# Two graph-attention layers followed by a routed mixture-of-experts feed-forward block

A Trainium2 kernel in Tile, and a series of changes to it. Each change is traced through the code, then its result is given.

Each graph-attention layer walks 49 blocks of 64 target nodes. It gathers edge rows by indirect DMA from `G`, forms attention weights on the vector and scalar engines, and accumulates messages by matmul into `Y`. In the second layer the follow-up work of each pair of blocks is cut into closures queued in `bg`: projection in `bg[0]`, residual, statistics and normalisation in `bg[1]`, transposes and router matmuls in `bg[2]`, and routing in `bg[3]`. `some(k, n)` pops these closures between the block stages, so the pop order is the written order of the instructions inside `tc.manual_schedule()`. Tiles share slots by tag: `Y`, `yh`, `yl` and `xb` have two, `xr` three, `x1` five, and `X`, `pt` and `rt` one each. Tile adds the semaphores, and a later phase runs the experts over the token lists.

## The inputs

The reference program's inputs, by name, type and shape:

~~~text
x: float32 [3125, 768]
src: int32 [50000]
dst: int32 [50000]
L0_gnn_W1: float32 [768, 768]
L0_gnn_a_src1: float32 [8, 96]
L0_gnn_a_dst1: float32 [8, 96]
L0_gnn_b1: float32 [768]
L0_gnn_W2: float32 [768, 768]
L0_gnn_a_src2: float32 [1, 768]
L0_gnn_a_dst2: float32 [1, 768]
L0_gnn_b2: float32 [768]
L0_ffn_router_w: float32 [8, 768]
L0_ffn_probe_w: float32 [24, 768]
L0_ffn_router_emb: float32 [8, 24]
L0_ffn_fatigue: float32 [8]
L0_ffn_energy: float32 [8]
L0_ffn_w_fast1: float32 [8, 768, 192]
L0_ffn_w_slow1: float32 [8, 768, 192]
L0_ffn_h_fast1: float32 [8, 768, 192]
L0_ffn_m_gate1: float32 [8]
L0_ffn_b1: float32 [8, 192]
L0_ffn_w_fast2: float32 [8, 192, 768]
L0_ffn_w_slow2: float32 [8, 192, 768]
L0_ffn_h_fast2: float32 [8, 192, 768]
L0_ffn_m_gate2: float32 [8]
L0_ffn_b2: float32 [8, 768]
~~~

## The kernel

This version passes the check below. Parts that the changes do not touch are left out, as marked.

~~~python
import math
from contextlib import ExitStack
import numpy as np
import concourse.bass as bass
import concourse.tile as tile
from concourse import mybir
F32 = mybir.dt.float32
F16 = mybir.dt.float16
BF = mybir.dt.bfloat16
I32 = mybir.dt.int32
AF = mybir.ActivationFunctionType
OP = mybir.AluOpType
AX = mybir.AxisListType
PSUM = bass.MemoryType.PSUM
DRAM = bass.MemoryType.DRAM
N = 3125
C = 768
E = 50000
NT = 25
NP = NT * 128
NB = 49
ET = 9
EC = 391
EP = 51456
LO = [0, 0, 8, 16, 24, 32, 40, 40, 40]
WIN = 24
RW = 16 + 2 * C
GW = RW + 32
H1 = 8
D1 = 96
CAP = ET * 128
MT = 56
PA = 16
MA = 25
W1W = 6 * 2 * 192 + 192
W2W = 4 * C
RR = 41
def constants():
# ... lines 39 to 56 left out
    c32[:, 390 + MT:] = 31 - np.arange(NT)
    return {"c16": c16, "c32": c32}
class K:
    pass
def build(tc, a, upto=99):
    nc = tc.nc
    V, A, T, G, SY = nc.vector, nc.scalar, nc.tensor, nc.gpsimd, nc.sync
    es = ExitStack()
    with es:
        per = es.enter_context(tc.tile_pool(name="per", bufs=1))
        dram = es.enter_context(tc.tile_pool(name="dram", bufs=1, space=DRAM))
        pstack = es.enter_context(ExitStack())
        gnn = pstack.enter_context(tc.tile_pool(name="gnn", bufs=1, side="right"))
        def dtile(name, shape, dt):
            if name in a:
                return a[name]
            return dram.tile(shape, dt, name=name)
        tab1 = dtile("tab1", [NP, RW // 2], I32)
        tab2 = dtile("tab2", [NP, RW // 2], I32)
        c16 = per.tile([128, 448 + ET * WIN + MT], F16)
        SY.dma_start(c16, a["c16"])
        c32 = per.tile([128, 390 + MT + NT], F32)
# ... lines 79 to 89 left out
        NFL = 256
        flg = per.tile([128, 2, NFL], F32)
        V.memset(flg, 0.0)
        nflag = [0, 0]
        def flag(kind=0):
            nflag[kind] += 1
            return flg[:, kind, nflag[kind] - 1:nflag[kind]]
        idx = gnn.tile([128, NB * ET], I32)
        drel = gnn.tile([128, NB * ET], F16)
        alall = gnn.tile([128, NT, 16], F32)
        aldm = gnn.tile([128, NB, 2, 2, 16], F16)
        V.memset(aldm, 0.0)
        ones = per.tile([128, 128], F16)
        V.memset(ones, 1.0)
        w2h = gnn.tile([128, 6, C], F16)
        w2l = gnn.tile([128, 6, C], F16)
        v2 = gnn.tile([96, 8, 4], F16)
        rwh = gnn.tile([128, 6, 2, RR], F16)
        w1d = dram.tile([8, 128, W1W], F16, name="w1d")
        w2d = dram.tile([8, 97, W2W], F16, name="w2d")
        tab3 = dtile("tab3", [NP, C], I32)
        rt = per.tile([128, NT, RR], F32)
        rf = per.tile([128, 6, RR], F32)
        b1c = gnn.tile([96, H1], F32)
        SY.dma_start(b1c, a["b1"].rearrange("(h p) -> p h", h=H1))
        lnb = gnn.tile([128, 1], F32)
# ... lines 116 to 127 left out
        def colmax(pool, pp, out, inp, w):
            ps = pp.tile([16, 128], F32, name="misc")
            T.transpose(ps[:w], inp, idf)
            m = pool.tile([16, 1], F32, name="cm")
            V.tensor_reduce(m[:w], ps[:w], op=OP.max, axis=AX.X)
            ps2 = pp.tile([128, 16], F32, name="misc")
            T.matmul(ps2[:, :w], m[:w].to_broadcast([w, 128]), idf[:w, :w], start=True, stop=True)
            V.tensor_copy(out, ps2[:, :w])
        def route_const(one, tn3, q3):
            def bload(name, shape):
                x = one.tile([128] + shape, F32, name=name)
                t = a[name]
                n = int(np.prod(shape))
                A.dma_start(x.rearrange("p a b -> p (a b)") if len(shape) == 2 else x,
                            bass.AP(tensor=t.tensor, offset=t.offset, ap=[[0, 128], [1, n]]))
                return x
# ... lines 144 to 146 left out
            gn = one.tile([128, 2, 8], F32, name="gn")
# ... lines 148 to 154 left out
        def route_part(one, rt, gn, tn3, q3, oh, gt, i0, i1):
            n = i1 - i0
            def bt(x):
                return x[:, :, None].to_broadcast([128, n, 8])
            def be(x):
                return x[:, None, :].to_broadcast([128, n, 8])
            n2 = one.tile([128, 4, n], F32, name="n2")
            lg = one.tile([128, n, 8], F32, name="lg")
            q = one.tile([128, n, 8], F32, name="q")
            mm_ = one.tile([128, 2, n], F32, name="mm_")
            ci = one.tile([128, n], F32, name="ci")
# ... lines 166 to 202 left out
        def route(one, rt):
            oh = one.tile([128, 2, NT, 8], F32, name="roh")
            gt = one.tile([128, 3, NT], F32, name="rgt")
            tn3 = one.tile([128, 3, NT], F32, name="tn3")
            q3 = one.tile([128, NT, 24], F32, name="q3")
            gn = route_const(one, tn3, q3)
            for _ in route_part(one, rt, gn, tn3, q3, oh, gt, 0, NT):
                pass
            return oh, gt, one.tile([128, NT, 8], F32, name="rq")
        with ExitStack() as p1:
            sb = p1.enter_context(tc.tile_pool(name="p1", bufs=2))
            one = p1.enter_context(tc.tile_pool(name="p1c", bufs=1))
            xs = p1.enter_context(tc.tile_pool(name="p1x", bufs=7))
            pp = p1.enter_context(tc.tile_pool(name="p1p", bufs=1, space=PSUM))
            xt = {}
            def load_x(i):
                xt[i] = xs.tile([128, C], F32, name="xt")
                SY.dma_start(xt[i], a["x"][128 * i:128 * i + 128, :])
            for i in range(5):
                load_x(i)
            w1r = [sb.tile([128, C], F32, name="w1r", bufs=3) for k in range(6)]
            for k in range(6):
                A.dma_start(w1r[k], a["W1"][128 * k:128 * k + 128, :])
            avec = one.tile([128, 2, C], F32)
# ... lines 227 to 229 left out
            edl = one.tile([128, EC + 1, 2], I32)
# ... lines 231 to 233 left out
            mv = one.tile([128, NT, 2], F32)
            rs = one.tile([128, NT], F32)
            tn = one.tile([128, 3, 5], F32)
            def stats(i):
                st = sb.tile([128, 2, 6], F32, name="st")
                V.bn_stats(st[:, 0], xt[i][:, 0:384])
                V.bn_stats(st[:, 1], xt[i][:, 384:768])
                V.bn_aggr(mv[:, i], st)
            def batch(g):
                for i in range(5 * g, 5 * g + 5):
                    stats(i)
                rsqrt(rs[:, 5 * g:5 * g + 5], mv[:, 5 * g:5 * g + 5, 1], tn, 16.0)
            XH, XL, XT = {}, {}, {}
            def norm(i):
                xn = sb.tile([128, C], F32, name="xn")
                V.tensor_scalar(xn, xt[i], mv[:, i, 0:1], rs[:, i:i + 1], op0=OP.subtract, op1=OP.mult)
                XH[i] = sb.tile([128, C], F16, name="xh")
                XL[i] = sb.tile([128, C], F16, name="xl")
                A.activation(XH[i], xn, AF.Copy)
                V.tensor_tensor(XL[i], xn, XH[i], op=OP.subtract)
            def transp(i):
                pt = pp.tile([128, 2, 8, 128], F16, name="pt")
                XT[i] = sb.tile([128, 2, 6, 128], F16, name="xT")
                for hl, s in ((0, XH[i]), (1, XL[i])):
                    for k in range(6):
                        T.transpose(pt[:, hl, k, :], s[:, 128 * k:128 * k + 128], idh)
                A.activation(XT[i], pt[:, :, 0:6, :], AF.Copy)
            w1h = one.tile([128, 6, C + 16], F16)
            w1l = one.tile([128, 6, C + 16], F16)
            vf = one.tile([128, 6, 2, H1], F32)
            def prep_w1(k):
# ... lines 265 to 267 left out
                for j in range(2):
                    tm = sb.tile([128, C], F32, name="tm")
# ... lines 270 to 280 left out
            dstf = one.tile([128, EC + 1], F32)
            cnt = one.tile([128, NB + 1], F32)
            cnth = one.tile([128, NB + 1], F16)
            cjunk = one.tile([128, EC], F16)
            stf = one.tile([128, NB + 1], F32)
            sti = one.tile([128, NB + 1], I32)
            eg = [one.tile([126, 256], I32, name=f"eg{g}") for g in range(4)]
            def counts(b0, b1):
                for b in range(b0, b1):
                    V.tensor_scalar(cjunk, dstf[:, 0:EC], float(64 * b), None, op0=OP.is_lt, op1=OP.add,
                                    accum_out=cnt[:, b:b + 1])
            def starts():
                V.tensor_copy(cnth, cnt)
                ps = pp.tile([128, NB + 1], F32, name="misc")
# ... lines 295 to 297 left out
                d = one.tile([128, NB], F32)
# ... lines 299 to 301 left out
            def run_load(b):
                g, k = divmod(b, 14)
                r = SY.value_load(sti[0:1, b:b + 1], min_val=0, max_val=E)
                SY.dma_start(eg[g][ET * k:ET * k + ET, :],
                             a["ed"][bass.ds(r, CAP), :].rearrange("(t p) c -> t (p c)", t=ET))
            def edges(g):
                w = 126 if g < 3 else 63
                ef = sb.tile([126, 2, 128], F32, name="ef")
                V.tensor_copy(ef[:w], eg[g][:w].rearrange("p (e c) -> p c e", c=2))
                ps = pp.tile([128, 2, 128], F32, name="misc")
# ... lines 312 to 315 left out
                q = sb.tile([128, 4, 126], F32, name="eq")
# ... lines 317 to 326 left out
            a2 = one.tile([128, 2, C], F32, name="avec")
# ... lines 328 to 330 left out
            v2f = one.tile([128, 6, 2], F32)
            v2d = dram.tile([C, 2], F32, name="v2d")
            v2g = one.tile([96, 8, 2], F32)
            def prep_w2(k):
                w = sb.tile([128, C], F32, name="w1r", bufs=3)
# ... lines 336 to 339 left out
                for j in range(2):
                    tm = sb.tile([128, C], F32, name="tm")
                    V.scalar_tensor_tensor(tm, w, 1.0, a2[:, j], op0=OP.mult, op1=OP.mult,
                                           accum_out=v2f[:, k, j:j + 1])
            def prep_v2():
                SY.dma_start(v2d.rearrange("(k p) j -> p k j", p=128), v2f)
                SY.dma_start(v2g, v2d.rearrange("(h p) j -> p h j", p=96))
                A.activation(v2[:, :, 0:2], v2g, AF.Copy, scale=256.0)
                V.scalar_tensor_tensor(v2[:, :, 2:4], v2g, 256.0, v2[:, :, 0:2], op0=OP.mult, op1=OP.subtract)
                V.tensor_reduce(flag()[0:96], v2[:, :, 2:4], op=OP.add, axis=AX.XY)
            mgb = one.tile([128, 2, 8], F32)
# ... lines 351 to 353 left out
            def moe1(e):
                r = [sb.tile([128, 6, 192], F32, name=f"r{j}", bufs=1) for j in range(3)]
# ... lines 356 to 359 left out
                o = sb.tile([128, 6, 2, 192], F16, name="o1", bufs=1)
# ... lines 361 to 364 left out
            def moe2(e):
                r = [sb.tile([128, 2, C], F32, name=f"s{j}", bufs=1) for j in range(3)]
# ... lines 367 to 372 left out
                o = sb.tile([97, 2, 2, C], F16, name="o2", bufs=1)
# ... lines 374 to 377 left out
            def moe_bias():
                bt = one.tile([64, 8, 192], F32)
# ... lines 380 to 382 left out
                bh = one.tile([64, 8, 192], F16)
                br = one.tile([128, 8, 192], F16)
# ... lines 385 to 390 left out
            def router_w():
                rw = one.tile([64, C], F32)
# ... lines 393 to 395 left out
                pw = one.tile([24, C], F32)
                SY.dma_start(pw, a["probe_w"])
                em = one.tile([8, 24], F32)
                SY.dma_start(em, a["router_emb"])
                q = one.tile([8, 24], F32)
                n2 = one.tile([8, 4], F32)
# ... lines 402 to 408 left out
                ps = pp.tile([128, 6, 64], F32, name="misc")
                T.transpose(ps[0:24, 0, 0:8], q, idf[0:8, 0:8])
                et = one.tile([24, 8], F32)
                V.tensor_copy(et, ps[0:24, 0, 0:8])
                for c0 in (0, 384):
                    ps = pp.tile([128, 384], F32, name="misc")
                    T.matmul(ps[0:8], et, pw[:, c0:c0 + 384], start=True, stop=True)
                    V.tensor_copy(rw[32:40, c0:c0 + 384], ps[0:8])
                ps = pp.tile([128, 6, 64], F32, name="misc")
# ... lines 418 to 423 left out
            def mm(i):
                ph = pp.tile([128, 1024], F32, name="ph", bufs=2)
# ... lines 426 to 433 left out
                tb = sb.tile([128, RW], F16, name="tb")
# ... lines 435 to 475 left out
            mx = one.tile([128, 16], F32)
# ... lines 477 to 479 left out
            M1 = one.tile([128, 16], F32)
            colmax(one, pp, M1, mx, 16)
            sp = one.tile([128, 8], F32)
# ... lines 483 to 485 left out
            alm = one.tile([128, NT, 16], F32)
            almh = one.tile([128, 2, NT, 16], F16)
# ... lines 488 to 507 left out
        gp = gstack.enter_context(tc.tile_pool(name="gp", bufs=1))
        mid = gstack.enter_context(tc.tile_pool(name="mid", bufs=1))
        big = gp.tile([128, 8 * (W1W + W2W)], F16, name="big")
        GB = []
# ... lines 512 to 517 left out
        roh = mid.tile([128, 2, NT, 8], F32)
        rgt = mid.tile([128, 3, NT], F32)
        rse = mid.tile([128, 8], F32)
        RD = []
        for j in range(2):
            r = mid.tile([128, 3, 2, H1], BF, name=f"rd{j}")
# ... lines 524 to 526 left out
        def layer(lp, pp, tab, H, aldm, smm, epi, bg=None, last=None):
            OH, OT, EE, AL, S = {}, {}, {}, {}, {}
            NCH = 2 * H
            for x in later:
                x.clear()
            def gather(b, t):
                G.indirect_dma_start(out=GB[b % 3][:, t, 0:RW].bitcast(I32), out_offset=None, in_=tab,
                                     in_offset=bass.IndirectOffsetOnAxis(ap=idx[:, ET * b + t:ET * b + t + 1], axis=0))
            def oh(b):
                OH[b] = lp.tile([128, ET + 1, 64], F16, name="oh", bufs=4)
                V.tensor_tensor(OH[b][:, :ET], iota64[:, None, :].to_broadcast([128, ET, 64]),
                                drel[:, ET * b:ET * b + ET, None].to_broadcast([128, ET, 64]), op=OP.is_equal)
                V.memset(OH[b][:, ET], 0.0)
            def tr(b):
                pt = pp.tile([128, 5, 128], F16, name="pt")
                for j in range(5):
                    T.transpose(pt[:, j, :], OH[b][:, 2 * j:2 * j + 2, :], idh)
                OT[b] = lp.tile([128, 5, 128], F16, name="oT", bufs=3)
                A.activation(OT[b], pt, AF.Copy)
            def ex(b):
                EE[b] = pp.tile([128, 512], F32, name="erz", bufs=2)
                e = EE[b][:, 0:10 * NCH].rearrange("p (j q n) -> p j (q n)", j=5, q=2)
                for j in range(5):
                    for hl in range(2):
                        T.matmul(e[:, j, :], OT[b][:, j, :], aldm[:, b, hl].rearrange("p q n -> p (q n)"),
                                 start=(hl == 0), stop=(hl == 1))
            def wt1(b):
                e = EE[b][:, 0:10 * NCH].rearrange("p (t n) -> p t n", n=NCH)[:, 0:ET]
                g = GB[b % 3][:, :, 0:2 * H].bitcast(F32)
                wk = AL[b] = K()
                u = lp.tile([128, ET, H], F32, name="u")
                V.tensor_tensor(u, e[:, :, 0:H], g, op=OP.add)
                V.scalar_tensor_tensor(u, u, 0.2, u, op0=OP.mult, op1=OP.max)
                V.tensor_tensor(u, u, e[:, :, H:], op=OP.subtract)
                wk.w = lp.tile([128, ET, H], F32, name="w")
                A.activation(wk.w, u, AF.Exp, bias=lnb, scale=2.0 ** -6)
                wk.mk = lp.tile([128, ET, WIN], mybir.dt.int16, name="mk")
                V.tensor_tensor(wk.mk, iwin, drel[:, ET * b:ET * b + ET, None].to_broadcast([128, ET, WIN]),
                                op=OP.is_equal)
                V.tensor_scalar(wk.w, wk.w, 2.0 ** 15, None, op0=OP.min)
                wk.h = lp.tile([128, 2, ET, H], F16, name="wh")
                A.activation(wk.h[:, 0], wk.w, AF.Copy)
                V.tensor_scalar(wk.mk, wk.mk, -1.0, None, op0=OP.mult)
                V.tensor_tensor(wk.h[:, 1], wk.w, wk.h[:, 0], op=OP.subtract)
            def zz(b):
                z = EE[b][:, 400:400 + H]
                wk = AL[b]
                for t in range(ET):
                    for hl in range(2):
                        T.matmul(z, OH[b][:, t:t + 2, :].rearrange("p t d -> p (t d)"), wk.h[:, hl, t, :],
                                 start=(t == 0 and hl == 0), stop=(t == ET - 1 and hl == 1))
            def wt2(b):
                z = EE[b][0:64, 400:400 + H]
                zc = lp.tile([64, H], F32, name="zc")
# ... lines 581 to 589 left out
            def rr(b):
                r = EE[b][:, 320:320 + 10 * H].rearrange("p (j q n) -> p j q n", j=5, q=2)
                for j in range(5):
                    for s in range(3):
                        T.matmul(r[:, j], OT[b][:, j, :], RD[b % 2][:, s, :, 0:H], start=(s == 0), stop=(s == 2))
            def wt3(b):
                r = EE[b][:, 320:320 + 10 * H].rearrange("p (t n) -> p t n", n=H)[:, 0:ET]
                wk = AL[b]
                wk.al = lp.tile([128, ET, H], F32, name="al")
                V.scalar_tensor_tensor(wk.al, wk.w, 2.0 ** 14, r, op0=OP.mult, op1=OP.mult)
                wk.ap = lp.tile([128, ET, 2, H, 2], F16, name="ap")
                A.activation(wk.ap[:, :, 0], wk.al[:, :, :, None].to_broadcast([128, ET, H, 2]), AF.Copy)
            def wt4(b):
# ... lines 603 to 605 left out
                S[b] = lp.tile([128, ET, 2, H, WIN], F16, name="S")
# ... lines 607 to 611 left out
            with tc.manual_schedule():
# ... lines 613 to 615 left out
                for it in range(-3, NB + 2 if bg else -3):
                    on = lambda d: 0 <= it + d < NB
                    def some(k, n):
                        while bg[k] and n > 0:
                            bg[k].pop(0)()
                            n -= 1
                    if on(1):
                        wt1(it + 1)
                    if it == NB:
                        last()
                    if on(-1):
                        epi(it - 1)
                    if on(0):
                        for t in range(0, 4):
                            smm(it, t, S[it])
                            if on(3):
                                gather(it + 3, t)
                    some(2, 1)
                    if on(1):
                        zz(it + 1)
                    if on(3):
                        oh(it + 3)
                    some(0, 1)
                    some(2, 1)
                    if on(1):
                        wt2(it + 1)
                        rr(it + 1)
                    if on(0):
                        for t in range(4, ET):
                            smm(it, t, S[it])
                            if on(3):
                                gather(it + 3, t)
                    some(1, 1)
                    if on(1):
                        wt3(it + 1)
                        wt4(it + 1)
                    some(1, 4)
                    some(3, 3)
                    if on(2):
                        ex(it + 2)
                    if on(3):
                        tr(it + 3)
                while bg and any(bg):
                    for k in range(4):
                        some(k, 1)
                for it in range(-3, -3 if bg else NB + 4):
                    on = lambda d: 0 <= it + d < NB
                    steps = epi(it - 1) if on(-1) else [lambda: None] * 5
                    todo = [list(x) for x in later]
                    for x in later:
                        x.clear()
                    def step(n):
                        for f in todo[n]:
                            f()
                        steps[n]()
# ... lines 671 to 707 left out
        al2 = mid.tile([128, NT, 2], F32)
        with ExitStack() as l1:
            lp = l1.enter_context(tc.tile_pool(name="l1", bufs=2))
            pp = l1.enter_context(tc.tile_pool(name="l1p", bufs=1, space=PSUM))
            Y, VH, VL = {}, {}, {}
            def smm1(b, t, S):
                if t == 0:
                    Y[b] = pp.tile([128, H1, 2, 64], F32, name="Y", bufs=2)
# ... lines 716 to 722 left out
            def epi1(b):
# ... lines 724 to 726 left out
                def s0():
                    q.a = lp.tile([96, H1, 64], F32, name="ea")
                    for h in range(H1):
                        A.activation(q.a[:, h], y[0:96, h, 0], AF.Identity, bias=b1c[:, h:h + 1], scale=2.0 ** -20)
                def s1():
                    V.scalar_tensor_tensor(q.a, y[0:96, :, 1], 2.0 ** -20, q.a, op0=OP.mult, op1=OP.add)
                    q.e = lp.tile([96, H1, 64], F32, name="ee")
                    A.activation(q.e, q.a, AF.Exp)
                def s2():
                    V.tensor_scalar(q.a, q.a, 0.0, -1.0, op0=OP.max, op1=OP.add)
                def s3():
                    V.scalar_tensor_tensor(q.a, q.e, 1.0, q.a, op0=OP.min, op1=OP.add)
                    if par == 0:
                        VH[i] = lp.tile([96, H1, 128], F16, name="vh")
                        VL[i] = lp.tile([96, H1, 128], F16, name="vl")
# ... lines 742 to 748 left out
                def s4():
                    if par == 0 and b < NB - 1:
                        return
                    tb = lp.tile([128, RW], F16, name="tb2")
                    pq = {}
                    def half(hl, v):
                        pq[hl] = pp.tile([128, 1024], F16, name="pq")
                        for h in range(H1):
                            T.transpose(pq[hl][:, D1 * h:D1 * h + D1], v[:, h, :], idh[0:96, 0:96])
                        A.activation(tb[:, 16 + C * hl:16 + C * hl + C], pq[hl][:, 0:C], AF.Copy)
# ... lines 759 to 765 left out
                    def fin():
                        pa = pq[1][:, C:C + 4].bitcast(F32)
                        V.tensor_scalar(al2[:, i], pa, 2.0 ** -8, None, op0=OP.mult)
                        V.tensor_copy(tb[:, 0:4].bitcast(F32), al2[:, i])
                        V.memset(tb[:, 4:16], 0.0)
                        SY.dma_start(tab2[128 * i:128 * i + 128, :], tb.bitcast(I32))
# ... lines 772 to 775 left out
            layer(lp, pp, tab1, H1, aldm, smm1, epi1)
        def drive(gen, bg):
            def run():
                try:
                    bg[next(gen)].append(run)
                except StopIteration:
                    pass
            return run
        LS = []
        for ph in range(2):
            m = (MA, MT - MA)[ph]
            q = K()
            q.idm = mid.tile([128, m], I32, name=f"idm{ph}")
            q.idg = mid.tile([128, m], I32, name=f"idg{ph}")
            q.gs = mid.tile([128, m], F32, name=f"gs{ph}")
            q.ei = mid.tile([128, m], I32, name=f"ei{ph}")
            LS.append(q)
        def lists(one, bank, ph):
            n, m, L = (PA, NT)[ph], (MA, MT - MA)[ph], LS[ph]
            valid = c32[:, 389:390]
            def be(x):
                return x[:, None, :].to_broadcast([128, n, 8])
# ... lines 798 to 800 left out
            val = one.tile([128, n, 2, 4], F16, name="val")
# ... lines 802 to 806 left out
            cnt = one.tile([128, n, 8], F16, name="cnt")
# ... lines 808 to 814 left out
            tot = one.tile([128, 3, n + 1, 8], F32, name="tot")
            pos = one.tile([128, n, 8], F32, name="pos")
# ... lines 817 to 829 left out
            ti = one.tile([128, 8], I32, name="ti")
            tf = one.tile([128, 3, 9], F32, name="tf")
# ... lines 832 to 851 left out
            lim = one.tile([128, 8], F32, name="lim")
            V.tensor_scalar(lim, rse, 128.0, None, op0=OP.mult)
            yield 3
            q = one.tile([128, n, 8], F32, name="q")
# ... lines 856 to 860 left out
            sl = one.tile([128, n, 2], F32, name="sl")
            sli = one.tile([128, n, 2], I32, name="sli")
            sl2 = one.tile([128, n, 2], I32, name="sl2")
            slp = one.tile([128, n * 2], F16, name="slp")
            slt = one.tile([128, n * 2], F16, name="slt")
# ... lines 866 to 868 left out
            if ph:
                q2 = one.tile([128, 2], F32, name="q2")
# ... lines 871 to 879 left out
            em = one.tile([128, m], F32, name="em")
# ... lines 881 to 885 left out
            ac = one.tile([128, 4, m], F32, name="ac")
            nn = 2 * n
            SG = 8
            vx = val.rearrange("p i k v -> p (i k) v")
            for n0 in range(0, nn, SG):
                w = min(SG, nn - n0)
                op_ = one.tile([128, SG, 128], F16, name="op")
                oe = one.tile([128, SG, m], F16, name="oe")
                om = one.tile([128, SG, 4, m], F16, name="om")
# ... lines 895 to 911 left out
            R = NP if ph else 128 * PA
# ... lines 913 to 918 left out
        alm2 = mid.tile([128, NB, 2, 2, 2], F16)
        V.memset(alm2, 0.0)
        with ExitStack() as l2:
            one = l2.enter_context(tc.tile_pool(name="l2c", bufs=1))
            pp = l2.enter_context(tc.tile_pool(name="l2q", bufs=1, space=PSUM))
            mx = one.tile([128, 2], F32)
            M2 = one.tile([128, 2], F32)
# ... lines 926 to 931 left out
            alm = one.tile([128, NT, 2], F32)
            almh = one.tile([128, 2, NT, 2], F16)
# ... lines 934 to 945 left out
        with ExitStack() as l2:
            lp = l2.enter_context(tc.tile_pool(name="l2", bufs=2))
            one = l2.enter_context(tc.tile_pool(name="l2d", bufs=1))
            pp = l2.enter_context(tc.tile_pool(name="l2p", bufs=1, space=PSUM))
            b2b = one.tile([128, C], F32)
            t = a["b2"]
            A.dma_start(b2b, bass.AP(tensor=t.tensor, offset=t.offset, ap=[[0, 128], [1, C]]))
            tn2 = one.tile([128, 3, 5], F32)
            mv2 = one.tile([128, NT, 2], F32)
            rs2 = one.tile([128, NT], F32)
            nm2 = one.tile([128, NT], F32)
            Y, YH, YL, XB = {}, {}, {}, {}
            def smm2(b, t, S):
                if t == 0:
                    Y[b] = pp.tile([128, 6, 64], F32, name="Y", bufs=2)
                y, g, lo = Y[b], GB[b % 3], LO[t]
                for k in range(6):
                    c = 16 + 128 * k
                    for j, (cc, hl) in enumerate(((c, 0), (c, 1), (c + C, 0))):
                        T.matmul(y[:, k, lo:lo + WIN], g[:, t, cc:cc + 128], S[:, t, hl, 0, :],
                                 start=(t == 0 and k == 0 and j == 0), stop=(t == ET - 1 and j == 2),
                                 skip_group_check=True)
            bg = [[], [], [], []]
            LG = 3
            Q = {}
            def pair(i):
                q = Q[i] = K()
                def w2mm(k0):
                    if k0 == 0:
                        q.ps = pp.tile([128, 1024], F32, name="X")
                    for k in range(k0, k0 + 3):
                        for j, (y, w) in enumerate(((YH[i], w2h), (YH[i], w2l), (YL[i], w2h))):
                            for n0, n1 in ((0, 512), (512, C)):
                                T.matmul(q.ps[:, n0:n1], y[:, k, :], w[:, k, n0:n1], start=(k == 0 and j == 0),
                                         stop=(k == 5 and j == 2))
                    if k0 == 3:
                        bg[1].append(x1)
                def x1():
                    q.x = lp.tile([128, C], F32, name="x1", bufs=LG + 2)
                    V.scalar_tensor_tensor(q.x, q.ps[:, 0:C], 2.0 ** -14, XB.pop(i), op0=OP.mult, op1=OP.add)
                    SY.dma_start(out[128 * i:128 * i + 128, :], q.x)
                    bg[1].append(stats)
                def stats():
                    st = lp.tile([128, 2, 6], F32, name="st")
                    V.bn_stats(st[:, 0], q.x[:, 0:384])
                    V.bn_stats(st[:, 1], q.x[:, 384:768])
                    V.bn_aggr(mv2[:, i], st)
                    if (i % LG == LG - 1 and i < 21) or i in (22, 23, 24):
                        g = i // LG * LG if i < 23 else i
                        rsqrt(rs2[:, g:i + 1], mv2[:, g:i + 1, 1], tn2, 16.0)
                        V.scalar_tensor_tensor(nm2[:, g:i + 1], mv2[:, g:i + 1, 0], -1.0, rs2[:, g:i + 1],
                                               op0=OP.mult, op1=OP.mult)
                        for j in range(g, i + 1):
                            bg[1].append(Q[j].ln)
                            bg[1].append(Q[j].lo)
                def ln():
                    q.n = lp.tile([128, C], F32, name="xn")
                    A.activation(q.n, q.x, AF.Identity, scale=rs2[:, i:i + 1], bias=nm2[:, i:i + 1])
                    q.t = lp.tile([128, 2 * C], F16, name="xr", bufs=3)
                    A.activation(q.t[:, 0:C], q.n, AF.Copy)
                def lo():
                    V.tensor_tensor(q.t[:, C:], q.n, q.t[:, 0:C], op=OP.subtract)
                    SY.dma_start(tab3[128 * i:128 * i + 128, :], q.t.bitcast(I32))
                    q.T = lp.tile([128, 12, 128], F16, name="xT")
                    bg[2].append(lambda: tr(0))
                    bg[2].append(lambda: tr(6))
                    bg[2].append(rtr)
                q.ln, q.lo = ln, lo
                def tr(k0):
                    pt = pp.tile([128, 6, 128], F16, name="pt")
                    for k in range(6):
                        T.transpose(pt[:, k, :], q.t[:, 128 * (k0 + k):128 * (k0 + k) + 128], idh)
                    A.activation(q.T[:, k0:k0 + 6], pt, AF.Copy)
                def rtr():
                    r = pp.tile([128, 512], F32, name="rt")
                    for k in range(6):
                        for j, (xl, hl) in enumerate(((0, 0), (0, 1), (6, 0))):
                            T.matmul(r[:, 0:RR], q.T[:, k + xl, :], rwh[:, k, hl], start=(k == 0 and j == 0),
                                     stop=(k == 5 and j == 2))
                    A.activation(rt[:, i], r[:, 0:RR], AF.Copy)
                    if i == PA - 1:
                        bg[3].append(drive(first(), bg))
                bg[0].append(lambda: w2mm(0))
                bg[0].append(lambda: w2mm(3))
            def epi2(b):
                y = Y.pop(b)
                i, par = divmod(b, 2)
                s = slice(64 * par, 64 * par + 64)
                if par == 0:
                    YH[i] = lp.tile([128, 6, 128], F16, name="yh")
                    YL[i] = lp.tile([128, 6, 128], F16, name="yl")
                    XB[i] = lp.tile([128, C], F32, name="xb")
                    SY.dma_start(XB[i], a["x"][128 * i:128 * i + 128, :])
                    if b == NB - 1:
                        V.memset(YH[i], 0.0)
                        V.memset(YL[i], 0.0)
                A.activation(YH[i][:, :, s], y, AF.Copy, scale=2.0 ** -14)
                def lo():
                    V.scalar_tensor_tensor(YL[i][:, :, s], y, 2.0 ** -14, YH[i][:, :, s], op0=OP.mult,
                                           op1=OP.subtract, accum_out=flag())
                    if par == 0:
                        bg[1].append(lambda: V.tensor_tensor(XB[i], XB[i], b2b, op=OP.add))
                    if par == 1 or b == NB - 1:
                        pair(i)
                bg[1].insert(0, lo)
            q3 = one.tile([128, NT, 24], F32)
            tn3 = one.tile([128, 3, NT], F32)
            gn = route_const(mid, tn3, q3)
            def first():
                yield from route_part(one, rt, gn, tn3, q3, roh, rgt, 0, PA)
                yield from lists(one, lambda: pp.tile([128, 512], F32, name="rt"), 0)
            def last():
                for e, w in [(0, 1), (5, 2), (6, 2), (7, 2)] + [(e, 1) for e in range(1, 8)] + [(e, 2) for e in range(5)]:
                    if w == 1:
                        A.dma_start(w1s[:, e], w1d[e])
                    else:
                        A.dma_start(w2s[:, e], w2d[e])
            layer(lp, pp, tab2, 1, alm2, smm2, epi2, bg, last)
        if "d_rt" in a:
            SY.dma_start(a["d_rt"], rt)
# ... lines 1066 to 1068 left out
        if upto == 2:
            return
        if upto == 3:
            return
        pstack.close()
        with ExitStack() as m:
            one = m.enter_context(tc.tile_pool(name="moc", bufs=1))
            sb = m.enter_context(tc.tile_pool(name="mo", bufs=2))
            pp = m.enter_context(tc.tile_pool(name="mop", bufs=1, space=PSUM))
            on16 = one.tile([128, 128], F16)
# ... lines 1079 to 1082 left out
            for j in range(2):
                h = one.tile([97, 2, 2, 128], F16, name=f"HT{j}")
                G.memset(h, 0.0)
                G.memset(h[96:97, 0, 0], 64.0)
                HT.append(h)
            for j in range(3):
                h = one.tile([128, W1W + 32], F16, name=f"S1{j}")
                G.memset(h[:, W1W:], 0.0)
                S1.append(h)
            yp = pp.tile([128, 2, C], F32, name="yp")
            q3 = one.tile([128, NT, 24], F32)
            tn3 = one.tile([128, 3, NT], F32)
            XG, S2, XT2 = {}, {}, {}
            def lst(t):
                return (LS[0], t, 128 * PA) if t < MA else (LS[1], t - MA, NP)
            def gather(t):
                L, u, R = lst(t)
                XG[t] = sb.tile([128, 2 * C], F16, name="xg", bufs=7)
                G.indirect_dma_start(out=XG[t].bitcast(I32), out_offset=None, in_=tab3[0:R],
                                     in_offset=bass.IndirectOffsetOnAxis(ap=L.idg[:, u:u + 1], axis=0))
            def stage(t):
                L, u, R = lst(t)
                S2[t] = sb.tile([97, W2W], F16, name="s2", bufs=4)
                r = V.value_load(L.ei[0:1, u:u + 1], min_val=0, max_val=7)
                V.tensor_copy(S1[t % 3][:, 0:W1W], w1s[:, bass.ds(r, 1), :].rearrange("p a b -> p (a b)"))
                V.tensor_copy(S2[t], w2s[:, bass.ds(r, 1), :].rearrange("p a b -> p (a b)"))
            def tr(t):
                pt = pp.tile([128, 16, 128], F16, name="pt")
                xg = XG.pop(t)
                for k in range(12):
                    T.transpose(pt[:, k + (2 if k > 5 else 0), :], xg[:, 128 * k:128 * k + 128], idh)
                XT2[t] = sb.tile([128, 12, 128], F16, name="xT")
                A.activation(XT2[t][:, 0:6], pt[:, 0:6], AF.Copy)
                A.activation(XT2[t][:, 6:12], pt[:, 8:14], AF.Copy)
            def mm1(t):
                hp = pp.tile([128, 2, 256], F32, name="hp", bufs=2)
# ... lines 1119 to 1127 left out
                rl = sb.tile([96, 2, 128], F32, name="rl")
                A.activation(rl, hp[0:96, :, 0:128], AF.Relu, scale=2.0 ** -9)
                hq = sb.tile([96, 2, 128], F32, name="hq")
# ... lines 1131 to 1135 left out
            def mm2(t):
# ... lines 1137 to 1145 left out
                ys = sb.tile([128, C], F32, name="ys", bufs=4)
# ... lines 1147 to 1149 left out
            def second():
                yield from route_part(one, rt, gn, tn3, q3, roh, rgt, PA, NT)
                yield from lists(one, lambda: pp.tile([128, 512], F32, name="rt"), 1)
# ... lines 1153 to 1157 left out
                    def more(n):
                        for _ in range(n):
                            for k in (2, 3):
                                if bg[k]:
                                    bg[k].pop(0)()
                                    break
# ... lines 1164 to 1178 left out
        bad = per.tile([128, 1], I32)
        with ExitStack() as m:
            one = m.enter_context(tc.tile_pool(name="fl", bufs=1))
            pp = m.enter_context(tc.tile_pool(name="flp", bufs=1, space=PSUM))
            k = one.tile([128, NFL], F32)
            V.tensor_scalar(k, flg[:, 0], -1e30, None, op0=OP.is_gt)
            V.scalar_tensor_tensor(k, flg[:, 0], 1e30, k, op0=OP.is_lt, op1=OP.mult)
            b2 = one.tile([128, 3], F32)
# ... lines 1187 to 1190 left out
            bh = one.tile([128, 1], F16)
            V.tensor_tensor(bh, b2[:, 0:1], b2[:, 1:2], op=OP.add)
            ps = pp.tile([128, 1], F32)
# ... lines 1194 to 1198 left out
def slow(tc, a, dram, c16, c32, rf, route, rsqrt):
    nc = tc.nc
    V, A, T, G, SY = nc.vector, nc.scalar, nc.tensor, nc.gpsimd, nc.sync
# ... lines 1202 to 1204 left out
    sh = dram.tile([NP, C + 8], F32, name="sh")
    sd = dram.tile([NP, 8], F32, name="sd")
    sv = dram.tile([NP, C], F32, name="sv")
    sx = dram.tile([NP, C], F32, name="sx")
    sn = dram.tile([NP, C], F32, name="sn")
    sr = dram.tile([NP, RR], F32, name="sr")
    sg = dram.tile([NP, 8], F32, name="sg")
    def bcast(pool, name, n):
        x = pool.tile([128, n], F32, name="bc_" + name)
        t = a[name]
        SY.dma_start(x, bass.AP(tensor=t.tensor, offset=t.offset, ap=[[0, 128], [1, n]]))
        return x
    def norm(sb, x, scale):
        st = sb.tile([128, 2, 6], F32, name="st")
        V.bn_stats(st[:, 0], x[:, 0:384])
        V.bn_stats(st[:, 1], x[:, 384:768])
        mv = sb.tile([128, 2], F32, name="mv")
        V.bn_aggr(mv, st)
        tn = sb.tile([128, 3, 1], F32, name="tn")
        rs = sb.tile([128, 1], F32, name="rs")
        rsqrt(rs, mv[:, 1:2], tn, scale)
        n = sb.tile([128, C], F32, name="n")
        V.tensor_scalar(n, x, mv[:, 0:1], rs, op0=OP.subtract, op1=OP.mult)
        return n
    def transposed(sb, pp, x):
        pt = pp.tile([128, 8, 128], F32, name="pt")
        for k in range(6):
            T.transpose(pt[:, k], x[:, 128 * k:128 * k + 128], idf)
        xT = sb.tile([128, 6, 128], F32, name="xT")
        V.tensor_copy(xT, pt[:, 0:6])
        return xT
    def project(src, W, As, Ad, H, ln):
        with ExitStack() as m:
            one = m.enter_context(tc.tile_pool(name="so", bufs=1))
            sb = m.enter_context(tc.tile_pool(name="ss", bufs=1))
            pp = m.enter_context(tc.tile_pool(name="sp", bufs=1, space=PSUM))
            w = one.tile([128, 6, C], F32)
            SY.dma_start(w, a[W].rearrange("(k p) c -> p k c", p=128))
            av = [bcast(one, As, C), bcast(one, Ad, C)]
            with tc.For_i(0, NT, 1) as i:
                x = sb.tile([128, C], F32, name="x")
# ... lines 1246 to 1248 left out
                ph = pp.tile([128, 1024], F32, name="ph")
# ... lines 1250 to 1252 left out
                h = sb.tile([128, C + 8], F32, name="h")
                V.memset(h[:, C:], 0.0)
                V.tensor_copy(h[:, 0:C], ph[:, 0:C])
                d = sb.tile([128, 8], F32, name="d")
                V.memset(d, 0.0)
                t = sb.tile([128, C], F32, name="t")
# ... lines 1259 to 1263 left out
    def gat(H, bias, last):
        D = C // H
        with ExitStack() as m:
            one = m.enter_context(tc.tile_pool(name="so", bufs=1))
            sb = m.enter_context(tc.tile_pool(name="ss", bufs=1))
            pp = m.enter_context(tc.tile_pool(name="sp", bufs=1, space=PSUM))
            bi = bcast(one, bias, C)
            off = one.tile([128, 1], F32)
            V.memset(off, -128.0)
            acc = one.tile([128, C + 8], F32)
            mx = one.tile([128, 8], F32)
            with tc.For_i(0, NT, 1) as b:
# ... lines 1276 to 1278 left out
                with tc.For_i(0, EC, 1) as t:
                    ed = sb.tile([128, 2], I32, name="ed")
                    SY.dma_start(ed, a["ed"][bass.ds(t * 128, 128), :])
                    df = sb.tile([128, 4], F32, name="df")
                    V.tensor_copy(df[:, 0:1], ed[:, 1:2])
                    V.tensor_scalar(df[:, 1:2], df[:, 0:1], float(NP - 1), None, op0=OP.min)
                    ix = sb.tile([128, 2, 1], I32, name="ix")
                    V.tensor_copy(ix[:, 0], ed[:, 0:1])
                    V.tensor_copy(ix[:, 1], df[:, 1:2])
                    g = sb.tile([128, C + 8], F32, name="g")
                    G.indirect_dma_start(out=g, out_offset=None, in_=sh,
                                         in_offset=bass.IndirectOffsetOnAxis(ap=ix[:, 0], axis=0))
                    dd = sb.tile([128, 8], F32, name="dd")
                    G.indirect_dma_start(out=dd, out_offset=None, in_=sd,
                                         in_offset=bass.IndirectOffsetOnAxis(ap=ix[:, 1], axis=0))
                    e = sb.tile([128, H], F32, name="e")
# ... lines 1295 to 1299 left out
                    O = sb.tile([128, 128], F32, name="O")
                    V.tensor_scalar(O, iota128, df[:, 1:2], None, op0=OP.is_equal)
                    Bm = sb.tile([128, 128], F32, name="Bm")
                    V.tensor_scalar(Bm, O, -1.0, 1e30, op0=OP.add, op1=OP.mult)
                    mn = sb.tile([128, 2, H], F32, name="mn")
                    tm = sb.tile([128, 128], F32, name="tm")
                    for h in range(H):
                        V.scalar_tensor_tensor(tm, O, e[:, h:h + 1], Bm, op0=OP.mult, op1=OP.add)
                        pm = pp.tile([128, 128], F32, name="pm")
# ... lines 1309 to 1314 left out
                    pm = pp.tile([128, 128], F32, name="pm")
                    T.transpose(pm, O, idf)
                    OT = sb.tile([128, 128], F32, name="OT")
                    V.tensor_copy(OT, pm)
                    pe = pp.tile([128, H], F32, name="pe")
                    T.matmul(pe, OT, mn[:, 0], start=True, stop=True)
                    w = sb.tile([128, H], F32, name="w")
# ... lines 1322 to 1325 left out
                    gw = sb.tile([128, H, D], F32, name="gw")
# ... lines 1327 to 1329 left out
                    ps = pp.tile([128, 1024], F32, name="ps")
                    pz = pp.tile([128, H], F32, name="pz")
# ... lines 1332 to 1339 left out
                z = sb.tile([128, H], F32, name="z")
                V.tensor_scalar(z, acc[:, C:C + H], 1e-16, None, op0=OP.add)
                V.reciprocal(z, z)
                r = sb.tile([128, C], F32, name="r")
# ... lines 1344 to 1346 left out
                if not last:
                    ee = sb.tile([128, C], F32, name="ee")
# ... lines 1349 to 1352 left out
                else:
                    x = sb.tile([128, C], F32, name="ee")
# ... lines 1355 to 1361 left out
    with ExitStack() as m:
        one = m.enter_context(tc.tile_pool(name="so", bufs=1))
        sb = m.enter_context(tc.tile_pool(name="ss", bufs=1))
        pp = m.enter_context(tc.tile_pool(name="sp", bufs=1, space=PSUM))
        rf256 = one.tile([128, 6, RR], F32)
        V.tensor_scalar(rf256, rf, 256.0, None, op0=OP.mult)
        with tc.For_i(0, NT, 1) as i:
            x = sb.tile([128, C], F32, name="x")
# ... lines 1370 to 1373 left out
            pr = pp.tile([128, RR], F32, name="pr")
            for k in range(6):
                T.matmul(pr, xT[:, k], rf256[:, k], start=(k == 0), stop=(k == 5))
            r = sb.tile([128, RR], F32, name="rr")
            V.tensor_copy(r, pr)
            SY.dma_start(sr[bass.ds(i * 128, 128), :], r)
        rt = one.tile([128, NT, RR], F32)
        SY.dma_start(rt, sr.rearrange("(i p) c -> p i c", p=128))
        oh, gt, q = route(one, rt)
        ge = one.tile([128, NT, 8], F32)
# ... lines 1384 to 1387 left out
    with ExitStack() as m:
        one = m.enter_context(tc.tile_pool(name="so", bufs=1))
        sb = m.enter_context(tc.tile_pool(name="ss", bufs=1))
        pp = m.enter_context(tc.tile_pool(name="sp", bufs=1, space=PSUM))
        w1 = one.tile([128, 8, 6, 192], F32)
        w2 = one.tile([96, 8, 2, C], F32)
        mg = [bcast(one, "m_gate1", 8), bcast(one, "m_gate2", 8)]
        bb1 = one.tile([96, 8, 2], F32)
        SY.dma_start(bb1, a["fb1"].rearrange("e (k p) -> p e k", p=96))
        for w, p, sfx, g in ((w1, 128, "1", mg[0]), (w2, 96, "2", mg[1])):
            for e in range(8):
                r = sb.tile([128, 1536], F32, name="raw")
# ... lines 1400 to 1406 left out
        with tc.For_i(0, NT, 1) as i:
            acc = sb.tile([128, C], F32, name="acc")
            SY.dma_start(acc, sx[bass.ds(i * 128, 128), :])
            n = sb.tile([128, C], F32, name="n")
            SY.dma_start(n, sn[bass.ds(i * 128, 128), :])
            ge = sb.tile([128, 8], F32, name="ge")
# ... lines 1413 to 1415 left out
            for e in range(8):
                hp = pp.tile([96, 2, 256], F32, name="hp")
# ... lines 1418 to 1420 left out
                h = sb.tile([96, 2, 128], F32, name="hh")
# ... lines 1422 to 1424 left out
                yp = pp.tile([128, 1024], F32, name="yp")
# ... lines 1426 to 1428 left out
                yb = sb.tile([128, C], F32, name="yb")
# ... lines 1430 to 1434 left out
_GNN = ["W1", "a_src1", "a_dst1", "b1", "W2", "a_src2", "a_dst2", "b2"]
_FFN = {"router_w": "router_w", "probe_w": "probe_w", "router_emb": "router_emb", "fatigue": "fatigue",
# ... lines 1437 to 1455 left out
def kernel(**inputs):
# ... lines 1457 to 1460 left out
    for n, v in layout(inputs).items():
        arrays["in_" + n] = v
        aps[n] = nc.dram_tensor("in_" + n, v.shape, mybir.dt.from_np(v.dtype), kind="ExternalInput").ap()
    aps["out"] = nc.dram_tensor("out_0", (NP, C), F32, kind="ExternalOutput").ap()
# ... lines 1465 to 1469 left out
~~~

## The check

Each version is built for the chip and then run in the instruction-level simulator with its race detector on. The run must end, and the outputs must be finite and agree with the reference within bounds. A version can fail by a data race (a PSUM bank conflict among them), a semaphore race, a deadlock, NaN or inf, wrong values, a read of memory that it has not written, or a refusal by the build. The simulator fills memory that was never written with NaN and refuses most reads of bytes that still belong to an earlier tile. Tile gives a tile its slot at its first write; tiles of one tag take their slots in the order in which the code first writes them, while other ready work may be reordered; a deadlock over slots is found when the kernel is built.

## Change 1, to the kernel above

~~~diff
--- before.py
+++ after.py
@@ -30,8 +30,8 @@
 D1 = 96
 CAP = ET * 128
 MT = 56
-PA = 16
-MA = 25
+PA = 15
+MA = -(-(256 * PA - 8 * 127) // 128)
 W1W = 6 * 2 * 192 + 192
 W2W = 4 * C
 RR = 41
@@ -656,8 +656,9 @@
                     if on(3):
                         tr(it + 3)
                 while bg and any(bg):
-                    for k in range(4):
-                        some(k, 1)
+                    for k in (0, 0, 1, 1, 1, 2, 3):
+                        if bg[k]:
+                            bg[k].pop(0)()
                 for it in range(-3, -3 if bg else NB + 4):
                     on = lambda d: 0 <= it + d < NB
                     steps = epi(it - 1) if on(-1) else [lambda: None] * 5
~~~

The change moves one token block from the first routing pass to the second, derives `MA` from `PA`, and drains `bg` after the loop in a weighted order. Two things are to be checked: whether any expert split of the first `PA` blocks fills all `MA` tiles that `lists` emits, and whether the new pop order frees the `X`, `xr` and `pt` slots before each next first write.

`roh` holds two one-hot rows per token, so 15 blocks give 256 * 15 = 3840 expert entries. Each of eight experts can leave at most 127 entries outside full tiles of 128, so at least 3840 - 1016 = 2824 lie in full tiles. 2824 / 128 is 22.06 and a tile count is whole, so every split fills 23. The new `MA` is 23, and `MT - MA` leaves 33. `if i == PA - 1` fires at pair 14, which ends the group 12 to 14, behind the earlier `rtr` calls in the FIFO `bg[2]`.

`w2mm(0)` of pair 23 is popped at `it == 49` and `w2mm(3)` at 50, where `bg[1]` then runs its `x1`, `stats`, `ln` and `lo`. Iteration 50 also pops the second `tr` of pair 21, so the drain starts with only 22 and 23 in `xr`. Round one pops both `w2mm` calls of 24, behind the `x1` of 23 that read `X`, then `x1`, `stats` and `ln` of 24, which takes 21's slot. Every `tr` writes its copy out of `pt` directly behind its transposes, so the next `tr` finds that slot released.

Verdict: it passes the check.

Result: the version passed the check.

## Change 2, on top of change 1

~~~diff
--- before.py
+++ after.py
@@ -616,6 +616,10 @@
                 for it in range(-3, NB + 2 if bg else -3):
                     on = lambda d: 0 <= it + d < NB
                     def some(k, n):
+                        if it in (NB - 2, NB - 1):
+                            if k != 1:
+                                return
+                            n = 1
                         while bg[k] and n > 0:
                             bg[k].pop(0)()
                             n -= 1
@@ -623,6 +627,10 @@
                         wt1(it + 1)
                     if it == NB:
                         last()
+                        while bg[0] or bg[1]:
+                            some(0, 2)
+                            some(1, 1)
+                            some(2, 3)
                     if on(-1):
                         epi(it - 1)
                     if on(0):
@@ -656,7 +664,7 @@
                     if on(3):
                         tr(it + 3)
                 while bg and any(bg):
-                    for k in (0, 0, 1, 1, 1, 2, 3):
+                    for k in range(4):
                         if bg[k]:
                             bg[k].pop(0)()
                 for it in range(-3, -3 if bg else NB + 4):
@@ -1058,9 +1066,9 @@
             def last():
                 for e, w in [(0, 1), (5, 2), (6, 2), (7, 2)] + [(e, 1) for e in range(1, 8)] + [(e, 2) for e in range(5)]:
                     if w == 1:
-                        A.dma_start(w1s[:, e], w1d[e])
+                        G.dma_start(w1s[:, e], w1d[e])
                     else:
-                        A.dma_start(w2s[:, e], w2d[e])
+                        G.dma_start(w2s[:, e], w2d[e])
             layer(lp, pp, tab2, 1, alm2, smm2, epi2, bg, last)
         if "d_rt" in a:
             SY.dma_start(a["d_rt"], rt)
~~~

The change throttles `some` in two late iterations, empties `bg[0]` and `bg[1]` before the last `epi`, restores round-robin draining, and issues `last`'s loads from `G`. Two things are to be checked: whether `YH`, `YL` and `XB` slots are free at each first write despite the postponed `w2mm` calls, and whether each `x1` precedes the next pair's first write of `X` in the inner drain.

`w2mm(3)` and `x1` of pair 21 are popped at `it == 46`, so the first writes of pair 23 at 47 find 21's slots in `YH`, `YL` and `XB` released. Iterations 47 and 48 pop nothing from `bg[0]`, but they open no further pair. Pair 24 is opened by `epi2(48)` at 49, below the new loop, which has by then issued every `w2mm` and `x1` of 22 and 23.

Round one of that loop pops `w2mm(0)` and `w2mm(3)` of 22, then `x1` of 22, the only item in `bg[1]`. Round two writes `X` for 23 behind that read, and round three pops `x1` of 23. `some(2, 3)` clears the `tr` calls left from pairs 19 and 20 in the first two rounds, while `ln` of 21 comes in round four, so `xr` has slots.

Pair 24 alone reaches the final drain, with `w2mm(3)` popped ahead of its `x1`. The loads on `G` follow the last gather, written at 45.

Verdict: it passes the check.

Result: the version passed the check.

## Change 3, on top of change 2

~~~diff
--- before.py
+++ after.py
@@ -629,8 +629,8 @@
                         last()
                         while bg[0] or bg[1]:
                             some(0, 2)
-                            some(1, 1)
-                            some(2, 3)
+                            while bg[1]:
+                                some(1, 1)
                     if on(-1):
                         epi(it - 1)
                     if on(0):
@@ -664,7 +664,7 @@
                     if on(3):
                         tr(it + 3)
                 while bg and any(bg):
-                    for k in range(4):
+                    for k in (0, 0, 1, 1, 1, 2, 3):
                         if bg[k]:
                             bg[k].pop(0)()
                 for it in range(-3, -3 if bg else NB + 4):
~~~

The change keeps the late throttle, empties `bg[1]` after each two `bg[0]` pops at `it == NB` without popping `bg[2]`, and weights the final drain. Two things are to be checked: whether every `ln` in that inner loop gets an `xr` slot without waiting on a `tr` still queued in `bg[2]`, and whether the final drain's order frees `X` and `pt` in time.

Two pops of `bg[2]` at `it == 45` and two at 46 take both `tr` of pair 18, its `rtr` and the first `tr` of 19. The throttle takes none at 47 and 48. At 49 `xr` thus has one free slot, and pairs 19 and 20 hold two. Round one of the loop pops both `w2mm` of 22, and `while bg[1]` runs on through `ln` and `lo` of 21 and 22. Round two reaches `ln` of 23.

`ln` of 21 takes the free slot. The second `tr` of 19 is written below the loop, but its transposes run on `T` and find `pt` free, so 22 gets 19's slot. Pairs 20, 21 and 22 now hold all three. `ln` of 23 needs 20's slot; the `tr` of 20 must first write `pt`; its one slot waits for the copy into `q.T` of 19 on `A`; that copy is written behind `ln` of 23, and `tc.manual_schedule()` keeps the written order. The circle is closed.

The final drain lies behind this point; it has only pair 24's `X` left to read.

Verdict: it deadlocks.

Result: the version deadlocked.

~~~text
DeadlockException: Deadlock detected!
Tile xr_33427 (needed by I-33428, InstActivation from kernel.py::1014) is waiting for a slot of tag 'xr' (without tag= or offset=, a tile's tag is its name) of pool 'l2' (bufs=3); all of that tag's slots are held by xr_32525, xr_33355, xr_33362.
If the tiles on a line above must be live at the same time, raise bufs= for their tag or give some of them another tag.
  line 1474, in kernel: with tile.TileContext(nc) as tc:
~~~

## Change 4, to the kernel above

~~~diff
--- before.py
+++ after.py
@@ -616,6 +616,10 @@
                 for it in range(-3, NB + 2 if bg else -3):
                     on = lambda d: 0 <= it + d < NB
                     def some(k, n):
+                        if it in (NB - 2, NB - 1):
+                            if k != 1:
+                                return
+                            n = 1
                         while bg[k] and n > 0:
                             bg[k].pop(0)()
                             n -= 1
~~~

The change makes `some` skip every queue but `bg[1]`, one pop per call, when `it` is `NB - 2` or `NB - 1`. Two things are to be checked: whether the `XB` slot that `epi2(NB - 1)` loads can be released by an `x1` that does not wait on it, and whether its `YH` and `YL` slots can be freed by `w2mm` calls that do not depend on its own writes.

`it == 46` pops `w2mm(3)` of pair 21, which leaves the two calls of 22 in `bg[0]`. Iterations 47 and 48 pop none, and `lo` of block 47 appends the two of 23. `epi2(48)` at 49 therefore finds both `xb` slots held by 22 and 23. `x1` of 22 is appended only by `w2mm(3)` of 22 at 50, and on `V` it stands behind `V.memset(YH[i], 0.0)` of pair 24.

That memset needs a `yh` slot, and 22 and 23 hold both. Until it runs, `A` stops at the activation that writes the same `YH[24]`. On `T` the written order after `epi2(48)` is: second `tr` of 19, left over by the throttle; `w2mm(0)` of 22; `rtr` of 19; first `tr` of 20; `w2mm(3)` of 22. `rtr` of 19 reads the `q.T` that the `tr` copies on `A`, behind the stopped activation.

So `w2mm(3)` of 22 waits for `A`, `A` for the memset, and the memset for `w2mm(3)` of 22 to release `YH[22]`. `x1` of 22 never frees `XB[22]`.

Verdict: it deadlocks.

Result: the version deadlocked.

~~~text
DeadlockException: Deadlock detected!
Tile xb_33270 (needed by I-33271, InstDMACopy from kernel.py::1042) is waiting for a slot of tag 'xb' (without tag= or offset=, a tile's tag is its name) of pool 'l2' (bufs=2); all of that tag's slots are held by xb_32226, xb_32871.
Tile yh_33268 (needed by I-33272, InstMemset from kernel.py::1044) is waiting for a slot of tag 'yh' (without tag= or offset=, a tile's tag is its name) of pool 'l2' (bufs=2); all of that tag's slots are held by yh_32224, yh_32869.
If the tiles on a line above must be live at the same time, raise bufs= for their tag or give some of them another tag.
  line 1469, in kernel: with tile.TileContext(nc) as tc:
~~~

## Change 5, on top of change 1

~~~diff
--- before.py
+++ after.py
@@ -616,6 +616,10 @@
                 for it in range(-3, NB + 2 if bg else -3):
                     on = lambda d: 0 <= it + d < NB
                     def some(k, n):
+                        if k != 1 and it > NB - 4:
+                            return
+                        if k == 1 and it > NB - 4:
+                            n = min(n, 1)
                         while bg[k] and n > 0:
                             bg[k].pop(0)()
                             n -= 1
@@ -656,7 +660,7 @@
                     if on(3):
                         tr(it + 3)
                 while bg and any(bg):
-                    for k in (0, 0, 1, 1, 1, 2, 3):
+                    for k in range(4):
                         if bg[k]:
                             bg[k].pop(0)()
                 for it in range(-3, -3 if bg else NB + 4):
~~~

The change limits `some`, from `it == NB - 3` to the loop's end, to single pops of `bg[1]`, and makes the final drain take one item per queue per round. Two things are to be checked: whether `epi2` can first write `YH` and `YL` while earlier `w2mm` reads remain queued, and whether the final drain runs each `x1` before the next `w2mm(0)` needs `X`.

`w2mm(0)` of pair 21 is popped at `it == 45`. From 46 to 50 `some(0, 1)` returns at once, so `w2mm(3)` of 21, which reads `YH[21]` and `YL[21]` for `k` 3 to 5, is written only in the final drain. At 47 `epi2(46)` opens pair 23 while 21 and 22 hold both slots of `yh` and of `xb`. The activation into `YH[23]` stops `A`, and the load of `XB[23]` waits for `x1` of 21, which only `w2mm(3)` of 21 appends.

`T` cannot reach that `w2mm(3)`. Before it in written order stands `smm2(48, 0)`, which first writes `Y[48]`. The two `Y` slots are held by blocks 46 and 47, and `Y[46]` is read by exactly the stopped activation. So `YH[23]` waits for `w2mm(3)` of 21, that call for `Y[48]` on `T`, and `Y[48]` for the activation that writes `YH[23]`.

The final drain is never reached; with one `bg[1]` pop per round it would also pop `x1` of 23 behind `ln` and `lo` of 21 and 22, three rounds after `w2mm(0)` of 24.

Verdict: it deadlocks.

Result: the version deadlocked.

~~~text
DeadlockException: Deadlock detected!
Tile xb_32821 (needed by I-32822, InstDMACopy from kernel.py::1043) is waiting for a slot of tag 'xb' (without tag= or offset=, a tile's tag is its name) of pool 'l2' (bufs=2); all of that tag's slots are held by xb_31574, xb_32236.
Tile yh_32819 (needed by I-32823, InstActivation from kernel.py::1047) is waiting for a slot of tag 'yh' (without tag= or offset=, a tile's tag is its name) of pool 'l2' (bufs=2); all of that tag's slots are held by yh_31572, yh_32234.
If the tiles on a line above must be live at the same time, raise bufs= for their tag or give some of them another tag.
  line 1470, in kernel: with tile.TileContext(nc) as tc:
~~~

## Change 6, on top of change 2

~~~diff
--- before.py
+++ after.py
@@ -664,7 +664,7 @@
                     if on(3):
                         tr(it + 3)
                 while bg and any(bg):
-                    for k in range(4):
+                    for k in (0, 0, 1, 2, 2, 2, 3):
                         if bg[k]:
                             bg[k].pop(0)()
                 for it in range(-3, -3 if bg else NB + 4):
@@ -988,7 +988,7 @@
                                 T.matmul(q.ps[:, n0:n1], y[:, k, :], w[:, k, n0:n1], start=(k == 0 and j == 0),
                                          stop=(k == 5 and j == 2))
                     if k0 == 3:
-                        bg[1].append(x1)
+                        bg[1].insert(0, x1)
                 def x1():
                     q.x = lp.tile([128, C], F32, name="x1", bufs=LG + 2)
                     V.scalar_tensor_tensor(q.x, q.ps[:, 0:C], 2.0 ** -14, XB.pop(i), op0=OP.mult, op1=OP.add)
~~~

The change puts `x1` at the front of `bg[1]` instead of its end, and has the final drain pop two from `bg[0]` and three from `bg[2]` per round. Two things are to be checked: whether the queued add of `b2b` to `XB[i]` always runs before `x1` pops `XB[i]`, and whether the reordered `x1`, `stats` and `lo` calls keep `Y`, `X` and `x1` slots available.

`lo` of an even block appends the `b2b` add, and `x1` of that pair exists only once its `w2mm(3)` is popped. The add of 22 is popped at `it == 46` and that of 23 at 47, and both `w2mm(3)` at 49. Before that, an add left over behind a group's `ln` and `lo` is popped one iteration later, two ahead of its `w2mm(3)`. For 24 the add is popped at 49, right after `lo`, and `w2mm(3)` comes in the final drain.

In unthrottled iterations an inserted `x1` stands before `lo`, yet five pops reach both, so `Y[b]` is read at `b + 1`, before `smm2(b + 2, 0)` needs its slot. At 47 and 48 `bg[0]` stands still, so no `x1` displaces `lo`.

At 49 round one pops `x1` of 22 before round two writes `X` for 23, whose `x1` is popped in that same round. Only 21, 22 and 23 then occupy the five `x1` slots. `some(2, 3)` has cleared pairs 19 and 20 by round two, and `ln` of 21 follows in round five.

Verdict: it passes the check.

Result: the version passed the check.

## Change 7, on top of change 2

~~~diff
--- before.py
+++ after.py
@@ -630,7 +630,6 @@
                         while bg[0] or bg[1]:
                             some(0, 2)
                             some(1, 1)
-                            some(2, 3)
                     if on(-1):
                         epi(it - 1)
                     if on(0):
@@ -988,7 +987,7 @@
                                 T.matmul(q.ps[:, n0:n1], y[:, k, :], w[:, k, n0:n1], start=(k == 0 and j == 0),
                                          stop=(k == 5 and j == 2))
                     if k0 == 3:
-                        bg[1].append(x1)
+                        bg[1].insert(0, x1)
                 def x1():
                     q.x = lp.tile([128, C], F32, name="x1", bufs=LG + 2)
                     V.scalar_tensor_tensor(q.x, q.ps[:, 0:C], 2.0 ** -14, XB.pop(i), op0=OP.mult, op1=OP.add)
~~~

The change drops the `bg[2]` pops from the drain at `it == NB` and puts `x1` at the front of `bg[1]`. Two things are to be checked: whether the add of `b2b` into `XB[i]` always runs before the `x1` that pops it, and whether each `ln` in that drain finds an `xr` slot that no `tr` still waiting in `bg[2]` has yet to read.

The `b2b` adds of pairs 22 and 23 are popped at `it == 46` and 47, while `w2mm(3)` of both, which inserts `x1`, is popped at 49. The add of 24 is popped at 49, ahead of that pair's `w2mm(3)`. `XB.pop(i)` therefore always follows the add.

`bg[2]` pops at 45 and 46 end with the first `tr` of 19, and the throttle pops nothing at 47 and 48. At 49 one `xr` slot is free, and 19 and 20 hold two. The first two rounds of the drain pop the `w2mm` and `x1` calls of 22 and 23, the next two their `stats`, then come `ln` and `lo` of 21, of 22, and `ln` of 23.

`ln` of 21 takes the free slot. The transposes of 19's second `tr`, written below the loop, can run on `T` because `pt` is free, so 22 takes that slot. `ln` of 23 then needs 20's slot. The `tr` of 20 waits for the one `pt` slot, which is held until `A` copies it for 19. In written order on `A` that copy stands behind `ln` of 23, so neither moves.

Verdict: it deadlocks.

Result: the version deadlocked.

~~~text
DeadlockException: Deadlock detected!
Tile xr_33427 (needed by I-33428, InstActivation from kernel.py::1013) is waiting for a slot of tag 'xr' (without tag= or offset=, a tile's tag is its name) of pool 'l2' (bufs=3); all of that tag's slots are held by xr_32525, xr_33413, xr_33420.
If the tiles on a line above must be live at the same time, raise bufs= for their tag or give some of them another tag.
  line 1473, in kernel: with tile.TileContext(nc) as tc:
~~~
